# A change to a kernel

A Trainium2 kernel in raw Bass. Each change is traced through the code before it is run; then its result is given, and at the end why.

## The inputs

From the reference program:

~~~python
kernel_name = 'mk_gnn_preln_d4_gnn_r32_c1ab6c'
~~~

The reference program's inputs, by name, type and shape:

~~~text
x: float32 [3125, 128]
src: int32 [103125]
dst: int32 [103125]
edge_type_8: int32 [103125]
L0_gnn_W_root: float32 [128, 128]
L0_gnn_W_rel: float32 [128, 128]
L0_gnn_b_rel: float32 [128]
L0_gnn_gamma: float32 [128]
L0_gnn_beta: float32 [128]
L1_gnn_W_self0: float32 [128, 128]
L1_gnn_W_neigh0: float32 [128, 128]
L1_gnn_b0: float32 [128]
L1_gnn_W_self1: float32 [128, 128]
L1_gnn_W_neigh1: float32 [128, 128]
L1_gnn_b1: float32 [128]
L2_gnn_W_src: float32 [128, 128]
L2_gnn_b_src: float32 [128]
L2_gnn_W_dst: float32 [128, 128]
L2_gnn_b_dst: float32 [128]
L2_gnn_att: float32 [8, 16]
L2_gnn_bias_out: float32 [128]
L2_gnn_ln_gamma: float32 [128]
L2_gnn_ln_beta: float32 [128]
L3_gnn_w1: float32 [8, 128, 128]
L3_gnn_sl1: float32 [128, 128]
L3_gnn_b1: float32 [128]
L3_gnn_w2: float32 [8, 128, 128]
L3_gnn_sl2: float32 [128, 128]
L3_gnn_b2: float32 [128]
~~~

## The kernel

This version passes the check below. Parts that the changes do not touch are left out, as marked.

~~~python
from contextlib import ExitStack
import concourse.bass as bass
from concourse import mybir
F32 = mybir.dt.float32
I32 = mybir.dt.int32
I16 = mybir.dt.int16
F16 = mybir.dt.float16
B16 = mybir.dt.bfloat16
ALU = mybir.AluOpType
ACT = mybir.ActivationFunctionType
AX = mybir.AxisListType
ENG = mybir.EngineType
P = 128
N = 3125
E = 103125
NT = -(-N // P)
NP = NT * P
LAST = N - (NT - 1) * P
ET = -(-E // P)
U = 13
IT = ET // U
PARTS = ((0, 3), (3, 6), (6, 9), (9, 11), (11, U))
W = 4096 + P
PAIRS = 33
PW = PAIRS * P
PIECES = 2 * ET
PT = U
RING = 3
SEG = 4 * P
R = 8
HEADS = 8
HD = P // HEADS
RW = P + HEADS
NCH = 8
CH = NP // NCH
EPS = 1e-5
BIG = 1e30
STRIDE = 512 - P
BANKS = 8
LAST_TILE = [(E - N + STRIDE * (j + 1) - 1) // P for j in range(BANKS - 1)] + [ET - 1]
LASTFIRST = NP - P
HI = NT
WD = 4
CELLS = HI * WD
KT = 7
STEPS_OF = 19
SLOTS = STEPS_OF + 1
EPOCHS = 84
MOMENTS_FROM, VARIANCE_AT, ROOT_AT, SHIFT_AT, RELU_FROM = 16, 42, 44, 48, 54
STEPS = EPOCHS * STEPS_OF
QUARTER = STEPS // 4
GROUP = 4
WORDS = SLOTS // 2
FEW = 8
WINDOWS = EPOCHS // GROUP
SPANNED = GROUP * STEPS_OF + 1
CHUNK = 112
CHUNKS = 7
DST = CHUNK * WD
BLOCKS = CHUNK * CHUNKS
assert (WINDOWS - 1) * GROUP * STEPS_OF - (ET - 1) >= CHUNK and GROUP * (4 + KT) <= RELU_FROM and RELU_FROM + NT <= EPOCHS
assert EPOCHS % GROUP == 0 and STEPS % 4 == 0 and STEPS >= ET + BLOCKS - 1 and KT * P >= BLOCKS
BEGUN = ((0, 4), (0, KT), (0, KT), (0, KT))
HELD = ((0, 4), (0, KT), (0, KT), (3, KT))
SIGNED = 4
MIDDLE = N // 2
assert QUARTER <= 4 * P and 3 * QUARTER - (BLOCKS - 1) >= 3 * P and BLOCKS * WD - (BLOCKS - 1) > N - ET and MIDDLE < 1567
assert BLOCKS * WD >= N and SLOTS % 4 == 0 and SLOTS // 4 * CELLS <= 512
assert PIECES <= PT * P and N + ET + P - 1 <= PW and ET % U == 0 and ET * P >= E and CH * 4 <= 2048
class Lane:
    def __init__(self, eng, sem):
        self.eng, self.sem, self.n = eng, sem, 0
    def after(self, *marks):
        if self.n:
            self.eng.wait_ge(self.sem, self.n)
        for sem, n in marks:
            self.eng.wait_ge(sem, n)
        return self.eng
    def need(self, *marks):
        for sem, n in marks:
            self.eng.wait_ge(sem, n)
        return self.eng
    def did(self, ins):
        ins.then_inc(self.sem, 1)
        self.n += 1
        return (self.sem, self.n)
    def now(self):
        return (self.sem, self.n)
class Dma:
    def __init__(self, sem):
        self.sem, self.n = sem, 0
    def did(self, ins):
        ins.then_inc(self.sem, 16)
        self.n += 16
        return (self.sem, self.n)
    def now(self):
        return (self.sem, self.n)
def build(nc, a, out):
    with ExitStack() as ctx:
        def sem(name):
            return ctx.enter_context(nc.semaphore(name))
        def sb(name, shape, dt=F32):
            return ctx.enter_context(nc.sbuf_tensor(name, shape, dt))
        V = Lane(nc.vector, sem("s_dve"))
        A = Lane(nc.scalar, sem("s_act"))
        T = Lane(nc.tensor, sem("s_pe"))
        G = Lane(nc.gpsimd, sem("s_pool"))
# ... lines 108 to 111 left out
        START = 16
# ... lines 113 to 117 left out
        X = sb("X", [P, NT, P])
        H = sb("H", [P, NT, P])
        trio = sb("trio", [P, 3 * NP])
        HT = trio[:, 0:NP]
# ... lines 122 to 124 left out
        pairs = trio[:, 0:PW]
        srcs = sb("srcs", [P, ET + U], I32)
        relidx = sb("relidx", [P, ET + U], I32)
        rel = sb("rel", [P, ET + U])
        d0 = sb("d0", [P, ET + U + 1], I32)
        d0row = sb("d0row", [1, IT + 1, 16], I32)
        offrow = sb("offrow", [1, IT + 1, 16], I32)
        pairrow = sb("pairrow", [1, IT + 1, 16], I32)
        pieceidx = sb("piece_column", [P, PT], I32)
        pieced = sb("piece_dst", [P, PT], I32)
        paircol = sb("pair_column", [P, PAIRS])
        below = {n: sb("tiles_" + n, [P, PAIRS]) for n in ("begun", "ended")}
        pairrel = sb("pair_node", [P, PAIRS])
        attw = sb("att_product", [P, P])
        pairoff = sb("pair_place", [1, PAIRS], I32)
        iota_i = sb("iota_i", [P, P], I32)
        iota = sb("iota", [P, P])
        ident = sb("ident", [P, P])
        ones = sb("ones", [P, P])
        zeros = sb("zeros", [P, 512], F16)
        Wt = {n: sb("w_" + n, [P, P]) for n in ("L0_rel", "L0_root", "L1_s0", "L1_n0", "L1_s1", "L1_n1",
                                                "L3_sl1", "L3_sl2")}
        wrel = sb("wrel", [P, R, P])
        bcol = {n: sb("c_" + n, [P, 1]) for n in ("L0_b_rel", "L0_gamma", "L0_beta",
                                                    "L3_b1", "L3_b2")}
        bfull = {n: sb("f_" + n, [P, P]) for n in ("L1_b0", "L1_b1", "L2_bias_out",
                                                   "L2_ln_gamma", "L2_ln_beta", "L2_att")}
        w_sd = sb("w_sd", [P, 2 * RW])
        b_sd = sb("b_sd", [P, 2 * RW])
        st = {n: sb("st_" + n, [P, NT]) for n in ("sum", "var", "sd", "rstd", "diff", "shift")}
        halves_of = sb("tile_moments", [P, NT, 6])
        spare = sb("table_spare", [P, 1])
        bn = {n: sb("bn_" + n, [P, 1]) for n in ("sd", "rstd", "scale", "shift")}
        bn_chunks, bn_all = sb("bn_moments", [P, NCH, 6]), sb("bn_mean_var", [P, 2])
        sums = ctx.enter_context(nc.psum_tensor("sums", [P, BANKS * 512], F32))
        pb = [sums[:, i * 512:(i + 1) * 512] for i in range(BANKS)]
        bank = sums[:, :].rearrange("p (j c) -> p j c", c=512)
        def dram(name, shape, dt=F32):
            return nc.dram_tensor(name, shape, dt, kind="Internal").ap()
        adj = dram("adj", [P, (KT * P + SPANNED) * CELLS])
        xs_t, xd_t = dram("xs_t", [NP, RW]), dram("xd_t", [W, RW])
        rel_t = [dram(f"rel_table{j}", [R * NP, P]) for j in (0, 1)]
        rel_tile = dram("rel_tile", [KT * P, P], F16)
        reg_row = dram("reg_row", [1, EPOCHS * WORDS], I32)
        step_row = dram("step_row", [1, STEPS + 1 + EPOCHS], F16)
        seg_tile = dram("seg_tile", [KT * P, SEG])
        piece_t = dram("piece_t", [HEADS, PT * P // 2, 4])
        scale_t = dram("scale_t", [PW, HEADS])
        s_in = Dma(sem("s_in"))
        s_x = Dma(sem("s_x"))
        s_par = Dma(sem("s_par"))
        mz = V.did(V.after().memset(X[:, NT - 1, :], 0.0))
        V.did(V.after().memset(srcs[:, ET:ET + U], 0))
        V.did(V.after().memset(rel[:, ET:ET + U], 0.0))
        V.did(V.after().memset(relidx[:, ET:ET + U], 0))
        d0z = V.did(V.after().memset(d0[:, ET:ET + U + 1], 0))
        V.did(V.after().memset(zeros[:, :], 0.0))
        onz = V.did(V.after().memset(ones[:, :], 1.0))
        dense = ExitStack()
        def tmp(stack, name, shape, dt=F32):
            return stack.enter_context(nc.sbuf_tensor(name, shape, dt))
        ground = ExitStack()
        arena = tmp(ground, "chunk_and_window", [P, CHUNK * CELLS])
        los = tmp(dense, "edge_lo", [P, EPOCHS, STEPS_OF], F16)
        cells = tmp(dense, "edge_cell", [P, EPOCHS, SLOTS], F16)
        iota_lo = tmp(dense, "iota_lo", [P, P, STEPS_OF], F16)
        iota_cell = tmp(dense, "iota_cell", [P, CELLS, 2], F16)
        stepwords = tmp(dense, "step_words", [EPOCHS, 16], I32)
        steprow = stepwords[:, :].bitcast(I16)
        dstf = invdeg[:, 4 * P:(4 + KT) * P].rearrange("p (k e) -> p k e", e=P)
        relf = invdeg[:, (4 + KT) * P:(4 + 2 * KT) * P].bitcast(F16)[:, 0:KT * P].rearrange("p (k e) -> p k e", e=P)
        twice = invdeg[:, (4 + 2 * KT) * P:(4 + 3 * KT) * P].rearrange("p (k e) -> p k e", e=P)
        seg = H[:, :, :].rearrange("p t d -> p (t d)")[:, 0:KT * 3 * P].rearrange("p (k a e) -> p k a e", k=KT, a=3)
        regrow = tmp(dense, "regrow", [1, EPOCHS * WORDS], I32)
        epochrow = tmp(dense, "epochrow", [1, WINDOWS, 16], I32)
        windowrow = tmp(dense, "windowrow", [1, WINDOWS], I32)
        early = ExitStack()
        srow = arena[:, 0:KT * P].bitcast(I32).rearrange("p (k e) -> p k e", e=P)
        lower = arena[:, KT * P:KT * P + KT * ET // 2].bitcast(B16)
        past = arena[:, 3720:3720 + KT * STEPS // 2].bitcast(F16).rearrange("p (k s) -> p k s", s=STEPS)
        iota_si = arena[:, 3720 + KT * STEPS // 2:3720 + KT * STEPS // 2 + STEPS].bitcast(I32)
        drow = tmp(early, "dst_rows", [P, KT, P], I32)
        dlast = tmp(early, "dst_last", [P, ET], I32)
        hi_i = tmp(early, "hi_i", [P, KT, P], I32)
        digits = tmp(early, "digits", [P, 3, KT, P], F16)
        at_tile = past
        ones16 = tmp(early, "ones16", [P, P], F16)
# ... lines 212 to 220 left out
        starts = tmp(early, "block_starts", [P, KT])
        bs = tmp(early, "step_block", [2, STEPS + 1 + EPOCHS], F16)
        offsets = tmp(early, "offsets", [2, 2])
        offset_rows = tmp(early, "offset_rows", [2, 2, P], F16)
        far = iota_si[:, :].bitcast(F32)
        b0 = tmp(early, "epoch_block", [1, EPOCHS])
        joint = tmp(early, "epoch_steps", [EPOCHS, SLOTS], F16)
        jr, turns = tmp(early, "step_slot", [EPOCHS, STEPS_OF]), tmp(early, "slot_bank", [EPOCHS, STEPS_OF])
        s_tabin, s_dlast, s_raw = Dma(sem("s_tabin")), Dma(sem("s_dst_last")), Dma(sem("s_raw_weights"))
        s_rowed, s_joint = Dma(sem("s_step_rows")), Dma(sem("s_epoch_firsts"))
# ... lines 231 to 255 left out
        def quarter(j):
            return slice(j * QUARTER, (j + 1) * QUARTER)
        V.did(V.after().memset(cells[:, :, STEPS_OF:SLOTS], 0.0))
        V.did(V.after(pio).tensor_copy(pid[:, :], pid_i[:, :]))
        V.did(V.after().tensor_scalar(first_d[:, :], pid[:, :], float(WD), None, ALU.mult))
# ... lines 261 to 300 left out
        for j, (lo, hi) in enumerate(BEGUN):
# ... lines 302 to 312 left out
        based = A.did(A.after().activation(
            bs[0:1, STEPS + 1:STEPS + 1 + EPOCHS].rearrange("p (w g) -> p w g", g=GROUP),
            bs[0:1, 0:STEPS].rearrange("p (w k) -> p w k", k=GROUP * STEPS_OF)[:, :, 0:1].to_broadcast([1, WINDOWS, GROUP]),
            ACT.Copy))
# ... lines 317 to 320 left out
        s_joint.did(nc.sync.dma_start(joint[:, 0:STEPS_OF],
                                      step_row[0:1, 0:STEPS].rearrange("a (e k) -> (a e) k", k=STEPS_OF)))
        s_joint.did(nc.sync.dma_start(joint[:, STEPS_OF:SLOTS],
                                      step_row[0:1, STEPS:STEPS + EPOCHS].rearrange("a (e k) -> (a e) k", k=1)))
        s_par.did(nc.sync.dma_start(wrel[:, :, :], a["L3_gnn_w1"].rearrange("r d e -> d r e")))
        for n, k in (("L0_b_rel", "L0_gnn_b_rel"), ("L0_gamma", "L0_gnn_gamma"), ("L0_beta", "L0_gnn_beta"),
# ... lines 327 to 341 left out
        def tiles_of_steps(j):
            lo, hi = HELD[j]
            V.did(V.need(bsd[j]).scalar_tensor_tensor(out=ts[:, quarter(j)], in0=pb[j][:, 0:QUARTER], scalar=-1.0,
                                                          in1=iota_s[:, quarter(j)], op0=ALU.add, op1=ALU.subtract))
            V.after()
            for k in range(lo, hi):
                m = V.did(nc.vector.tensor_scalar(at_tile[:, k, quarter(j)], ts[:, quarter(j)], minus_pid[:, k:k + 1], None,
                                                  ALU.is_equal))
            return m
# ... lines 351 to 356 left out
        def look(b, j, plane, offset=None):
            lo, hi = HELD[j]
            for k in range(lo, hi):
                m = nc.tensor.matmul(pb[b][:, 0:QUARTER], digits[:, plane, k, :], at_tile[:, k, quarter(j)],
                                     start=(k == lo), stop=(k == hi - 1 and offset is None))
            if offset is not None:
                m = nc.tensor.matmul(pb[b][:, 0:QUARTER], offset_rows[:, offset, :], bs[:, quarter(j)], start=False, stop=True)
            return T.did(m)
        def cells_of_quarter(j):
            return V.did(V.need(spread[j], placed_c[j]).scalar_tensor_tensor(
                out=cells[:, 21 * j:21 * j + 21, 0:STEPS_OF], in0=far[:, quarter(j)].rearrange("p (e k) -> p e k", k=STEPS_OF),
                scalar=WD * WD / 4.0, in1=pb[j][:, 0:QUARTER].rearrange("p (e k) -> p e k", k=STEPS_OF),
                op0=ALU.is_lt, op1=ALU.mult))
        ehot_n, estep_n, ebuilt_n, eout_n = sem("s_epoch_hots"), sem("s_epoch_steps"), sem("s_epoch_built"), sem("s_epoch_out")
        LO, CELL = P * STEPS_OF // 2, SLOTS * CELLS // 2
        hot_lo = [t[:, 0:LO].bitcast(F16).rearrange("p (l k) -> p l k", k=STEPS_OF) for t in (B1T, HT)]
        hot_cell = [t[:, LO:LO + CELL].bitcast(F16).rearrange("p (g c k) -> p g c k", c=CELLS, k=2) for t in (B1T, HT)]
        def compare_epoch(e):
            nc.vector.tensor_tensor(hot_lo[e % 2][:, :, :], iota_lo[:, :, :],
                                    los[:, e, :].unsqueeze(1).to_broadcast([P, P, STEPS_OF]), ALU.is_equal)
            couples = cells[:, e, :].rearrange("p (g k) -> p g k", k=2)
            nc.vector.tensor_tensor(hot_cell[e % 2][:, :, :, :],
                                    iota_cell[:, :, :].unsqueeze(1).to_broadcast([P, SLOTS // 2, CELLS, 2]),
                                    couples.unsqueeze(2).to_broadcast([P, SLOTS // 2, CELLS, 2]),
                                    ALU.is_equal).then_inc(ehot_n, 1)
        placed_d, placed_c, spread, lod, celled = [], [], [], [], []
        for j in range(4):
            T.need(found[j], centred)
            if j > 1:
                T.need(lod[j - 2], spread[j - 2])
            placed_d.append(look(4 + j, j, 1, 0))
            T.need(both, bsd[j])
            placed_c.append(look(j, j, 2, 1))
            T.need(within)
            if j > 1:
                T.need(celled[j - 2])
            looked = look((6, 7, 4, 5)[j], j, 0)
            A.need(placed_d[j])
            spread.append(A.did(nc.scalar.activation(far[:, quarter(j)], pb[4 + j][:, 0:QUARTER], ACT.Square,
                                                     bias=centre[:, 0:1])))
            A.need(looked)
            lod.append(A.did(nc.scalar.activation(los[:, 21 * j:21 * j + 21, :].rearrange("p e k -> p (e k)"),
                                                  pb[(6, 7, 4, 5)[j]][:, 0:QUARTER], ACT.Copy)))
            celled.append(cells_of_quarter(j))
            if j == 0:
                V.after(lod[0])
                compare_epoch(0)
            if j == 1:
                A.did(nc.scalar.activation(dstf[:, :, :], drow[:, :, :], ACT.Copy))
                copied = A.did(nc.scalar.activation(twice, twice.bitcast(I32), ACT.Copy))
                V.need(s_joint.now())
                V.did(nc.vector.tensor_scalar(jr[:, :], joint[:, 0:STEPS_OF], joint[:, 0:1], None, ALU.subtract))
                V.did(nc.vector.tensor_scalar(steprow[:, STEPS_OF:SLOTS], joint[:, 0:1], joint[:, STEPS_OF:SLOTS],
                                              float(CELLS), ALU.subtract, ALU.mult))
                V.did(V.after().tensor_scalar(turns[:, :], jr[:, :], float(SLOTS // 4), None, ALU.is_ge))
                for q in (2, 3):
                    V.did(V.after().scalar_tensor_tensor(out=turns[:, :], in0=jr[:, :], scalar=float(q * SLOTS // 4),
                                                         in1=turns[:, :], op0=ALU.is_ge, op1=ALU.add))
                V.did(V.after().tensor_scalar(jr[:, :], jr[:, :], float(CELLS), None, ALU.mult))
                stepped = V.did(V.after().scalar_tensor_tensor(
                    out=steprow[:, 0:STEPS_OF], in0=turns[:, :], scalar=float(512 - SLOTS // 4 * CELLS), in1=jr[:, :],
                    op0=ALU.mult, op1=ALU.add))
                b0w = b0[:, :].rearrange("p (w g) -> p w g", g=GROUP)
                V.did(nc.vector.tensor_scalar(b0[:, :], steps_of[:, :, 0], -1.0, float(CELLS), ALU.add, ALU.mult))
                V.did(V.after().tensor_copy(windowrow[:, :], b0w[:, :, 0]))
                windowed = V.did(V.after().tensor_tensor(epochrow[0:1, :, 0:GROUP], b0w,
                                                         b0w[:, :, 0:1].to_broadcast([1, WINDOWS, GROUP]), ALU.subtract))
        s_regs = Dma(sem("s_register_row"))
        nc.sync.wait_ge(*stepped)
        regged = s_regs.did(nc.sync.dma_start(reg_row.rearrange("a (e k) -> (a e) k", k=WORDS), stepwords[:, 0:WORDS]))
        nc.sync.wait_ge(*regged)
        regged = s_regs.did(nc.sync.dma_start(regrow[:, :], reg_row))
        T.need(idn, s_raw.now(), lod[2])
        for j, n in enumerate(raw):
            tw = T.did(nc.tensor.transpose(pb[4][:, j * P:(j + 1) * P], wraw[n], ident[:, :]))
        A.need(tw)
        for j, n in enumerate(raw):
            A.did(nc.scalar.activation(Wt[n][:, :], pb[4][:, j * P:(j + 1) * P], ACT.Copy))
        wt_ready = A.now()
        last_evac = {b: wt_ready for b in (4, 5, 6, 7)}
        rot = [0]
        def groups(per_bank=4):
            for g in range(0, NT, per_bank):
                b = 4 + rot[0] % 4
                rot[0] += 1
                yield b, list(range(g, min(g + per_bank, NT)))
        def turn(src_tiles, evac, *marks):
            T.need(*marks)
            for b, tiles in groups():
                T.need(last_evac[b])
                for j, t in enumerate(tiles):
                    m = T.did(nc.tensor.transpose(pb[b][:, j * P:(j + 1) * P], src_tiles(t), ident[:, :]))
                last_evac[b] = evac(pb[b][:, 0:len(tiles) * P], tiles, m)
        def product(terms, evac, *marks, per_bank=4, width=P):
            T.need(*marks)
            for b, tiles in groups(per_bank):
                T.need(last_evac[b])
                w = width
                for j, t in enumerate(tiles):
                    for n, (lhs, rhs) in enumerate(terms):
                        m = nc.tensor.matmul(pb[b][:, j * w:(j + 1) * w], lhs[:, t * P:(t + 1) * P], rhs,
                                             start=(n == 0), stop=(n == len(terms) - 1))
                    m = T.did(m)
                last_evac[b] = evac(pb[b][:, 0:len(tiles) * w], tiles, m)
        def tiles_of(arr, tiles):
            return arr[:, tiles[0]:tiles[-1] + 1, :].rearrange("p t d -> p (t d)")
        def cols_of(arr, tiles):
            return arr[:, tiles[0] * P:(tiles[-1] + 1) * P]
        def to(dst, view, func=ACT.Copy):
            def evac(ps, tiles, m):
                A.need(m)
                return A.did(nc.scalar.activation(view(dst, tiles), ps, func))
            return evac
        def add_to_x(ps, tiles, m):
            V.after(m)
            xv = tiles_of(X, tiles)
            return V.did(nc.vector.tensor_tensor(xv, xv, ps, ALU.add))
        def plus_row(dst, row, then=None):
            def evac(ps, tiles, m):
                V.after(m)
                w = row.shape[1]
                rb = row[:, :].unsqueeze(1).to_broadcast([P, len(tiles), w])
                m = V.did(nc.vector.tensor_tensor(dst[:, tiles[0]:tiles[-1] + 1, :],
                                                  ps.rearrange("p (t d) -> p t d", d=w), rb, ALU.add))
                return then(tiles, m) if then else m
            return evac
        def plus_own(ps, tiles, m):
            V.after(m)
            m = V.did(nc.vector.tensor_tensor(tiles_of(H, tiles), ps, tiles_of(B1, tiles), ALU.add))
            A.did(A.after(m).activation(tiles_of(H, tiles), tiles_of(H, tiles), ACT.Relu))
            return m
        def tile_moments(src, tiles):
            V.after()
            for t in tiles:
                m = V.did(nc.vector.bn_stats(halves_of[:, t, :], src[:, t, :]))
            return m
        def table_of(function):
            A.did(nc.scalar.activation(spare[:, :], ones[:, 0:1], function))
        def rows_variance(lo, hi):
            (me, se), (mo, so) = ((halves_of[:, lo:hi, j], halves_of[:, lo:hi, j + 1]) for j in (1, 4))
            twice_mean, diff, var = (st[n][:, lo:hi] for n in ("sum", "diff", "var"))
            V.did(V.after().tensor_tensor(diff, me, mo, ALU.subtract))
            V.did(nc.vector.tensor_tensor(var, se, so, ALU.add))
            V.did(nc.vector.tensor_tensor(twice_mean, me, mo, ALU.add))
            V.did(V.after().scalar_tensor_tensor(out=diff, in0=diff, scalar=P / 4.0, in1=diff, op0=ALU.mult, op1=ALU.mult))
            V.did(V.after().tensor_tensor(var, var, diff, ALU.add))
            return V.did(V.after().tensor_scalar(var, var, 1.0 / P, EPS, ALU.mult, ALU.add))
        def rows_shift(lo, hi, *marks):
            V.did(V.after(*marks).reciprocal(st["rstd"][:, lo:hi], st["sd"][:, lo:hi]))
            return V.did(V.after().scalar_tensor_tensor(out=st["shift"][:, lo:hi], in0=st["sum"][:, lo:hi], scalar=-0.5,
                                                        in1=st["rstd"][:, lo:hi], op0=ALU.mult, op1=ALU.mult))
        def join_moments(lo, hi):
            m = rows_variance(lo, hi)
            m = A.did(A.after(m).activation(st["sd"][:, lo:hi], st["var"][:, lo:hi], ACT.Sqrt))
            return rows_shift(lo, hi, m)
        def relu_tiles(tiles):
            for t in tiles:
                m = A.did(nc.scalar.activation(H[:, t, :], X[:, t, :], ACT.Relu, bias=st["shift"][:, t:t + 1],
                                               scale=st["rstd"][:, t:t + 1]))
            return m
        def turn_tiles(tiles, m, on_vector=True):
# ... lines 518 to 522 left out
            if on_vector:
                V.need(m)
                last_evac[b] = V.did(nc.vector.tensor_copy(cols_of(HT, tiles), pb[b][:, 0:len(tiles) * P]))
            else:
                A.need(m)
                last_evac[b] = A.did(nc.scalar.activation(cols_of(HT, tiles), pb[b][:, 0:len(tiles) * P], ACT.Copy))
            return last_evac[b]
        def relu_and_turn(lo, hi, joined):
            A.need(joined)
            for g in range(lo, hi, 4):
                tiles = list(range(g, min(g + 4, hi)))
                m = turn_tiles(tiles, relu_tiles(tiles))
            return m
        s_tab = Dma(sem("s_tab"))
        def slot(t):
            return (rows if t % (2 * U) < U else win)[:, t % U, :]
        def slot_sem(t):
            return (s_row if t % (2 * U) < U else s_odd)[t % U]
        def round_hots(i):
            return (hot, pbc)[i % 2]
        def zeros_into_banks(start, stop):
            for j in range(BANKS):
                w = 1 if stop else 512
                m = nc.tensor.matmul(pb[j][:, 0:w], zeros[:, 0:P], zeros[:, 0:w], start=start, stop=stop)
            return T.did(m)
        def clear_banks():
            T.need(A.now(), V.now())
            return zeros_into_banks(start=True, stop=False)
# ... lines 551 to 553 left out
            def gather_rows_of_tiles():
                nc.gpsimd.wait_ge(*tabled)
                nc.gpsimd.wait_ge(*ready)
                for t in range(ET):
                    nc.gpsimd.wait_ge(summed_n, summed0 + max(0, t - 2 * U + 1))
                    nc.gpsimd.indirect_dma_start(
                        slot(t), None, table[:, :],
                        bass.IndirectOffsetOnAxis(ap=index[:, t:t + 1], axis=0)).then_inc(slot_sem(t), 16)
            def compare_rounds():
                nc.vector.wait_ge(summed_n, summed0)
                for i in range(IT):
                    if i > 1:
                        nc.vector.wait_ge(summed_n, summed0 + (i - 1) * U)
                    for k in range(U):
                        t = i * U + k
                        made = nc.vector.tensor_scalar(round_hots(i)[:, k, :], iota[:, :], rel[:, t:t + 1], None,
                                                       ALU.is_equal)
                    made.then_inc(hots_n, 1)
            def places(i):
                return nc.values_load_multi_w_load_instructions(
                    offrow[0:1, i, 0:U], engines=(ENG.PE,), min_val=0, max_val=BANKS * 512 - P,
                    skip_runtime_bounds_check_because="clamped on the chip")[1]
# ... lines 576 to 599 left out
        def own_into_banks(w):
            clear_banks()
            for j in range(BANKS):
                lo = j * STRIDE
                n = STRIDE if j < BANKS - 1 else 512
                nc.tensor.matmul(pb[j][:, 0:n], Wt[w][:, :], HT[:, lo:lo + n], start=False, stop=False)
        def fold_bank(j, dst, relu=False, **bias):
            lo, own = j * STRIDE, P if j else 0
            end = STRIDE if j < BANKS - 1 else 512
            plain = ACT.Identity if bias else ACT.Copy
            m = A.did(nc.scalar.activation(dst[:, lo + own:lo + end], pb[j][:, own:end], ACT.Relu if relu else plain, **bias))
            if j < BANKS - 1:
                m = A.did(nc.scalar.activation(dst[:, lo + STRIDE:lo + 512], pb[j][:, STRIDE:512], plain, **bias))
# ... lines 613 to 618 left out
        def tiles_of_bank(j):
            return list(range(3 * j, 3 * j + 3 if j < BANKS - 1 else NT))
        def turn_bank(j, src, folded, add):
            T.need(folded[j])
            tiles = tiles_of_bank(j)
            for i, t in enumerate(tiles):
                m = T.did(nc.tensor.transpose(pb[j][:, i * P:(i + 1) * P], src[:, t * P:(t + 1) * P], ident[:, :]))
            last_evac[j] = add(pb[j][:, 0:len(tiles) * P], tiles, m)
            return tiles
        early.close()
        build = ExitStack()
        filled = [tmp(build, "adj_window", [P, SPANNED * CELLS]), arena[:, 0:SPANNED * CELLS]]
        G.need(V.now(), T.now(), A.now())
        wiped = [G.did(nc.gpsimd.memset(filled[j][:, SLOTS * CELLS * (1 - j):], 0.0)) for j in (0, 1)]
        G.need(copied)
        G.did(G.after().memset(seg[:, :, 1, 0:1], 1.0))
        G.did(G.after().tensor_tensor(seg[:, :, 1, 1:P], dstf[:, :, 1:P], dstf[:, :, 0:P - 1], ALU.subtract))
        G.did(G.after().tensor_scalar(seg[:, :, 0, :], seg[:, :, 1, :], 1.0, -BIG, ALU.min, ALU.mult))
        G.did(G.after().tensor_scalar(seg[:, :, 1, :], seg[:, :, 1, :], 1.0, -1.0, ALU.min, ALU.mult))
        G.did(G.after().tensor_scalar(seg[:, :, 2, :], seg[:, :, 1, :], 1.0, None, ALU.add))
        G.did(G.after().memset(seg[:, :, 1, P - 1:P], -BIG))
        G.did(G.after().tensor_copy(seg[:, :, 1, 0:P - 1], seg[:, :, 0, 1:P]))
        G.did(G.after().tensor_tensor(twice, twice, dstf, ALU.subtract))
        G.did(G.after().tensor_scalar(twice, twice, 1.0, 1.0, ALU.min, ALU.add))
        relled = G.did(G.after().tensor_tensor(relf, dstf[:, :, :],
                                               dstf[:, :, 0:1].to_broadcast([P, KT, P]), ALU.subtract))
        s_seg = Dma(sem("s_segments"))
        s_adj = sem("s_adj_stored")
        root_n = sem("s_first_root")
        s_held = [Dma(sem("s_chunk0")), Dma(sem("s_chunk1"))]
        held = [None, arena[:, :].rearrange("p (b h w) -> p b h w", h=HI, w=WD)]
        first_norm = {}
        def compare_epochs():
            V.after(lod[3])
            for e in range(1, EPOCHS):
                if e == MOMENTS_FROM:
                    V.need(s_x.now())
                if e > 1:
                    nc.vector.wait_ge(estep_n, e - 1)
                compare_epoch(e)
                if MOMENTS_FROM <= e < MOMENTS_FROM + NT:
                    tile_moments(X, [e - MOMENTS_FROM])
                if e == VARIANCE_AT:
                    first_norm["variance"] = rows_variance(0, NT)
                if e == SHIFT_AT:
                    first_norm["shift"] = rows_shift(0, NT, (root_n, 1))
        def places_of(e, lo, hi):
            row = regrow[:, :].bitcast(I16)[0:1, e * SLOTS + lo:e * SLOTS + hi] if e else steprow[0:1, lo:hi]
            place = nc.values_load_multi_w_load_instructions(
                row, engines=(ENG.PE,), min_val=0, max_val=(SPANNED - 1) * CELLS,
                skip_runtime_bounds_check_because="made on the chip from counts")[1]
            return [nc.s_assert_within(v, 0, 2048 - CELLS, skip_runtime_bounds_check_because="made on the chip")
                    for v in place[:STEPS_OF - lo]] + list(place[STEPS_OF - lo:])
        def count_edges():
            T.need(stepped)
            place = {0: places_of(0, 0, SLOTS)}
            T.need(celled[3], A.now())
            for e in range(EPOCHS):
                half = sums[:, (e % 2) * 2048:(e % 2 + 1) * 2048]
                if e > 1:
                    nc.tensor.wait_ge(eout_n, e - 1)
                for j in range(4):
                    nc.tensor.matmul(half[:, j * 512:j * 512 + SLOTS // 4 * CELLS], zeros[:, 0:P],
                                     zeros[:, 0:SLOTS // 4 * CELLS], start=True, stop=False)
                nc.tensor.wait_ge(ehot_n, e + 1)
                places = place.pop(e)
                for k in range(STEPS_OF):
                    if e % GROUP == 2 and k == FEW:
                        places = places + places_of(e, FEW, SLOTS)
                    m = nc.tensor.matmul(half[:, bass.ds(places[k], CELLS)], hot_lo[e % 2][:, :, k], hot_cell[e % 2][:, k // 2, :, k % 2],
                                         start=False, stop=False)
                m.then_inc(estep_n, 1)
                for j in range(1 if e else 0, 4):
                    m = nc.tensor.matmul(half[:, j * 512:j * 512 + 1], zeros[:, 0:P], zeros[:, 0:1], start=False, stop=True)
                if e == 0:
                    T.need(regged)
                    place.update({1: places_of(1, 0, SLOTS), 2: places_of(2, 0, FEW)})
                if e % GROUP == 2:
                    place[e + 1] = places_of(e + 1, 0, SLOTS)
                if e:
                    nc.tensor.wait_ge(eout_n, e)
                    m = nc.tensor.matmul(half[:, 0:CELLS], ident[:, :],
                                     filled[(e - 1) // GROUP % 2][:, bass.ds(places[STEPS_OF], CELLS)],
                                     start=False, stop=True)
                m.then_inc(ebuilt_n, 1)
                if e + 1 < EPOCHS and e % GROUP == GROUP - 1:
                    place.update((n, places_of(n, 0, SLOTS)) for n in (e + 1, e + 2))
                    place[e + 3] = places_of(e + 3, 0, FEW)
        def move_out():
            A.need(windowed, celled[3])
            for w in range(WINDOWS):
                at = nc.values_load_multi_w_load_instructions(
                    epochrow[0:1, w, 0:GROUP], engines=(ENG.Activation,), min_val=0,
                    max_val=(SPANNED - SLOTS) * CELLS, skip_runtime_bounds_check_because="made on the chip from counts")[1]
                if w == 1:
                    nc.scalar.wait_ge(*wiped[1])
                elif w:
                    nc.scalar.wait_ge(s_adj, 16 * (w - 1))
                for g in range(GROUP):
# ... lines 718 to 723 left out
                    nc.scalar.activation(
                        filled[w % 2][:, bass.ds(at[g], SLOTS * CELLS)].rearrange("p (a c) -> p a c", a=4),
                        bank[:, (e % 2) * 4:(e % 2) * 4 + 4, 0:SLOTS // 4 * CELLS], ACT.Copy).then_inc(eout_n, 1)
                    if e == ROOT_AT:
                        A.need(first_norm["variance"])
# ... lines 729 to 752 left out
        def load_chunk(c, b, *marks):
            for mark in marks:
                nc.sync.wait_ge(*mark)
            s_held[b].did(nc.sync.dma_start(held[b][:, :, :, :].rearrange("p b h w -> p (b h w)"),
                                            adj[:, c * CHUNK * CELLS:(c + 1) * CHUNK * CELLS]))
# ... lines 758 to 760 left out
        move_out()
        T.need((ebuilt_n, EPOCHS), (eout_n, EPOCHS))
        A.need((eout_n, EPOCHS))
        V.need((estep_n, EPOCHS), (eout_n, EPOCHS))
        build.close()
        dense.close()
        dense = ExitStack()
        AT = tmp(dense, "sumsT", [P, NP])
        held[0] = tmp(dense, "adj_chunk", [P, CHUNK, HI, WD])
        dsum = B1T[:, NP - DST:NP].rearrange("p (b w) -> p b w", w=WD)
        nc.sync.wait_ge(s_adj, 16 * WINDOWS)
        nc.sync.wait_ge(eout_n, EPOCHS)
        nc.sync.wait_ge(ehot_n, EPOCHS)
        nc.sync.wait_ge(ebuilt_n, EPOCHS)
        A.need(s_seg.now())
        def aggregate(order, first, tables, drained, evict, beside=None, after=None):
            for n, c in enumerate(order):
# ... lines 778 to 783 left out
                m = T.did(m)
                extra = beside(c, b) if beside else m
                if n + 2 < len(order):
                    load_chunk(order[n + 2], b, m, extra)
# ... lines 788 to 791 left out
        def dst_of(t, c):
            return t[:, c * DST:(c + 1) * DST]
        def keep(c, ps, m):
            A.need(m)
            return A.did(nc.scalar.activation(dst_of(AT, c), ps, ACT.Copy))
        def keep_mean(c, ps, m):
            V.need(m)
            return V.did(nc.vector.tensor_tensor(dst_of(AT, c), ps, dst_of(invdeg, c), ALU.mult))
# ... lines 800 to 849 left out
        def places_of(place, firsts):
            V.did(V.after().tensor_scalar(place, firsts, float(STRIDE), None, ALU.is_ge))
            for j in range(2, BANKS):
                V.did(V.after().scalar_tensor_tensor(out=place, in0=firsts, scalar=float(j * STRIDE),
                                                     in1=place, op0=ALU.is_ge, op1=ALU.add))
            V.did(V.after().scalar_tensor_tensor(out=place, in0=place, scalar=float(P),
                                                 in1=firsts, op0=ALU.mult, op1=ALU.add))
            return V.did(V.after().tensor_scalar(place, place, float(BANKS * 512 - P), None, ALU.min))
        def count_tiles(n, g):
            compare = ALU.is_le if n == "begun" else ALU.is_lt
            V.did(V.after().tensor_tensor(under, edge_of[n].unsqueeze(1).to_broadcast([P, 3, ET]),
                                          paircol[:, 3 * g:3 * g + 3].unsqueeze(2).to_broadcast([P, 3, ET]), compare))
            V.did(V.after().tensor_reduce(below[n][:, 3 * g:3 * g + 3], under, AX.X, ALU.add))
        def while_first(n):
            if n == 0:
                index_work()
            elif n < 6:
                count_tiles("begun", 2 * n - 2)
                count_tiles("begun", 2 * n - 1)
        def while_second(n):
            if n == 0:
                count_tiles("begun", 10)
                count_tiles("ended", 10)
            elif n < 6:
                count_tiles("ended", 2 * n - 2)
                count_tiles("ended", 2 * n - 1)
# ... lines 876 to 893 left out
        V.did(V.after().scalar_tensor_tensor(out=bn["shift"][:, :], in0=mean, scalar=-1.0, in1=bn["scale"][:, :],
                                             op0=ALU.mult, op1=ALU.mult))
# ... lines 896 to 899 left out
        for b, tiles in groups():
# ... lines 901 to 907 left out
            if tiles[-1] in (15, NT - 1):
                joined.append(join_moments(0 if tiles[-1] == 15 else 16, tiles[-1] + 1))
        V.need(T.now())
        relu_and_turn(0, 16, joined[0])
# ... lines 912 to 925 left out
        for lo, n in ((0, P), (P, P), (2 * P, PW * HEADS // P - 2 * P)):
# ... lines 927 to 935 left out
        def products(tiles, neighbours, own):
            b = 4 + rot[0] % 4
            rot[0] += 1
            T.need(last_evac[b])
            for j, t in enumerate(tiles):
                nc.tensor.matmul(pb[b][:, j * P:(j + 1) * P], AT[:, t * P:(t + 1) * P], Wt[neighbours][:, :],
                                 start=True, stop=False)
                m = T.did(nc.tensor.matmul(pb[b][:, j * P:(j + 1) * P], HT[:, t * P:(t + 1) * P], Wt[own][:, :],
                                           start=False, stop=True))
            return b, m
# ... lines 946 to 961 left out
        def next_rows(tiles, mark):
            T.need(mark)
            b, m = products(tiles, "L1_n1", "L1_s1")
            last_evac[b] = add_to_x(pb[b][:, 0:len(tiles) * P], tiles, m)
            tile_moments(X, tiles)
        def second_products(n):
            kept.append(V.now())
            while_second(n)
            if n:
                next_rows(summed_tiles[n - 1], kept[n - 1])
# ... lines 972 to 981 left out
        HOTS = (RING + 2) * U * RW
# ... lines 983 to 990 left out
        KH = U * HEADS
# ... lines 992 to 1007 left out
        local, peak, share, weight, before, behind = (tmp(attend, "piece_" + n, [KH, P]) for n in (
            "local", "peak", "share", "weight", "before", "behind"))
# ... lines 1010 to 1015 left out
        def node_rows(tiles, turned):
            T.need(turned)
            for t in tiles:
                b = t % 4
                T.need(*([last_row[b]] if b in last_row else []))
                m = T.did(nc.tensor.matmul(pb[b][:, 0:2 * RW], HT[:, t * P:(t + 1) * P], w_sd[:, :], start=True, stop=True))
                last_row[b] = m = plus_row(both, b_sd)(pb[b][:, 0:2 * RW], [t], m)
# ... lines 1023 to 1048 left out
        V.did(V.after().scalar_tensor_tensor(out=pairrel[:, :], in0=pairrel[:, :], scalar=1.0, in1=whole[:, :],
                                             op0=ALU.add, op1=ALU.mult))
# ... lines 1051 to 1061 left out
        KEPT = (512 - P) // U
        QUART = U * P // 4
        spread = pb[1][:, 0:QUART]
        rel_halves = rel_tile[0:ET, :].rearrange("t e -> (t e)").rearrange("(q w) -> q w", w=2 * QUART)
        def rel_columns(r):
            n = min(KEPT, IT - r) * U
            return nc.scalar.activation(pb[0][:, 0:n], rel[:, r * U:r * U + n], ACT.Copy)
# ... lines 1069 to 1081 left out
        STORED = (0, 16, 32, 48, 56, IT)
        NPARTS = len(PARTS)
        def gather_round_rows():
            nc.gpsimd.wait_ge(*tables_stored)
            for r in range(IT):
                if r >= RING:
                    nc.gpsimd.wait_ge(msg_n, r - RING + 1)
                for c, (lo, hi) in enumerate(PARTS):
                    for k in range(lo, hi):
                        t = r * U + k
                        nc.gpsimd.indirect_dma_start(
                            rows[r % RING][:, k * RW:(k + 1) * RW], None, xs_t[:, :],
                            bass.IndirectOffsetOnAxis(ap=srcs[:, t:t + 1], axis=0)).then_inc(s_rows[r % RING][c], 16)
# ... lines 1095 to 1109 left out
        def store_ends(lo, hi):
            nc.sync.wait_ge(alpha_n, hi)
            for h in range(HEADS):
                s_ends.did(nc.sync.dma_start(piece_t[h, lo * U:hi * U, :].rearrange("(i k) s -> k i s", k=U),
                                             ends[h * U:(h + 1) * U, lo:hi, :]))
        def feed_rounds():
            nc.sync.wait_ge(*s_seg.now())
            nc.sync.wait_ge(*tables_stored)
            for r in range(IT):
                load_round(r)
                if r - 1 in STORED[1:-1]:
                    store_ends(STORED[STORED.index(r - 1) - 1], r - 1)
            store_ends(STORED[-2], IT)
# ... lines 1123 to 1138 left out
        def turn_alphas(r):
            nc.tensor.wait_ge(alpha_n, r + 1)
            nc.tensor.transpose(pb[4][:, P:P + KH], alpha[:, :], ident[0:KH, 0:KH]).then_inc(bt_n, 1)
        def spread_rels(r, j):
            q = 2 * r + j // 2
            if j % 2 == 0:
                nc.tensor.wait_ge(s_relrow[q % 3], 16 * (q // 3 + 1))
            if r or j:
                nc.tensor.wait_ge(hotT_n, 4 * r + j)
            nc.tensor.matmul(spread, onerow[:, :], relrow[:, q % 3, j % 2 * QUART:(j % 2 + 1) * QUART],
                             start=True, stop=True).then_inc(spread_n, 1)
        def spread_flags(r):
            nc.tensor.wait_ge(s_flag[r % 2], 16 * (r // 2 + 1))
            nc.tensor.matmul(pb[5][0:KH, 0:SEG], heads[:, :, :].rearrange("k h j -> k (h j)"), flags[:, r % 2, :],
                             start=True, stop=True).then_inc(flag_n, 1)
        def turn_logits(r):
            nc.tensor.wait_ge(lg_n, NPARTS * (r + 1))
            nc.tensor.matmul(pb[4][0:KH, 0:P], line[:, :], ident[:, :], start=True, stop=False)
            nc.tensor.matmul(pb[4][0:KH, 0:P], lgs[:, :], ident[:, :], start=False, stop=True).then_inc(lt_n, 1)
# ... lines 1158 to 1194 left out
        def sum_messages(r, c):
            q = NPARTS * r + c
            if c == 0:
                nc.tensor.wait_ge(hot_n, r + 1)
                nc.tensor.wait_ge(msg_n, r + 1)
            if q > 1:
                nc.tensor.wait_ge(out_n, (q - 2) // NPARTS * U + PARTS[(q - 2) % NPARTS][1])
            lo, hi = PARTS[c]
            for k in range(lo, hi):
                m = nc.tensor.matmul(pb[6 + q % 2][:, (k - lo) * P:(k - lo + 1) * P], msg[:, k * P:(k + 1) * P],
                                     hot[r % 2][:, k * P:(k + 1) * P], start=True, stop=True)
            m.then_inc(num_n, 1)
        def positive_part(r, c):
            lo, hi = PARTS[c]
            q = NPARTS * r + c
            nc.scalar.wait_ge(edge_n, q + 1)
            if r:
                nc.scalar.wait_ge(lg_n, q - NPARTS + 1)
            ev = pb[2 + q % 2][:, 0:(hi - lo) * RW].rearrange("p (k d) -> p k d", d=RW)
            nc.scalar.activation(line[:, :].rearrange("p (h k) -> p k h", k=U)[:, lo:hi, :], ev[:, :, P:RW], ACT.Copy)
            nc.scalar.activation(rl[:, c, 0:(hi - lo) * P].rearrange("p (k d) -> p k d", d=P), ev[:, :, 0:P],
                                 ACT.Relu, scale=0.8).then_inc(rl_n, 1)
        def put_sums(r, c, at):
            lo, hi = PARTS[c]
            q = NPARTS * r + c
            nc.scalar.wait_ge(num_n, q + 1)
            for k in range(lo, hi):
                if r or k:
                    nc.scalar.wait_ge(out_n, r * U + k)
                nc.scalar.activation(pairs[:, bass.ds(at[k], P)], pb[6 + q % 2][:, (k - lo) * P:(k - lo + 1) * P],
                                     ACT.Copy).then_inc(out_n, 1)
# ... lines 1226 to 1258 left out
        def turned_hots(r, j):
            nc.vector.wait_ge(spread_n, 4 * r + j + 1)
            if r > 1 and j == 0:
                nc.vector.wait_ge(edge_n, NPARTS * (r - 1))
            nc.vector.tensor_scalar(hotT[r % 2][:, j * QUART:(j + 1) * QUART], spread, paircol[:, 0:1], None,
                                    ALU.is_equal).then_inc(hotT_n, 1)
# ... lines 1265 to 1277 left out
        def messages(r):
            nc.vector.wait_ge(bt_n, r + 1)
            av = pb[4][:, P:P + KH].rearrange("p (h k) -> p k h", k=U).unsqueeze(3).to_broadcast([P, U, HEADS, HD])
            nc.vector.tensor_tensor(msg.rearrange("p (k h c) -> p k h c", h=HEADS, c=HD),
                                    rows[r % RING].rearrange("p (k d) -> p k d", d=RW)[:, :, 0:P]
                                    .rearrange("p k (h c) -> p k h c", c=HD),
                                    av, ALU.mult).then_inc(msg_n, 1)
# ... lines 1285 to 1321 left out
        def weigh_rounds():
# ... lines 1323 to 1331 left out
            V.did(nc.vector.memset(single[:, :], 1.0))
            for row, edge in ((peakrow, -BIG), (sumrow, 0.0)):
                V.did(nc.vector.memset(row[:, :, :], edge))
            V.did(V.after().tensor_scalar(begins[:, :], keeps[:, :], 1.0, BIG, ALU.subtract, ALU.mult))
            V.did(nc.vector.tensor_scalar(finishes[:, :], lasts[:, :], 1.0, BIG, ALU.subtract, ALU.mult))
# ... lines 1337 to 1362 left out
        def halves(v):
            return v[:, :].rearrange("q (t s) -> q t s", s=2)
        def to_rows(b, columns):
            for n, col in enumerate(columns):
                m = nc.tensor.transpose(pb[b][0:1, n * KH:(n + 1) * KH], col, ident[0:KH, 0:KH])
            return T.did(m)
        def to_columns(b, row):
            nc.tensor.transpose(pb[b][0:KH, 256:257], row[0:1, 0, 0:KH], ident[0:1, 0:1])
            return T.did(nc.tensor.transpose(pb[b][0:KH, 257:258], row[0:1, 1, 2:KH + 2], ident[0:1, 0:1]))
        def chunk_rows(b, row, link, edge, op0, op1):
            V.did(nc.vector.tensor_tensor_scan(row[0:1, 0, 1:KH + 1], link[0:1, 0, :], pb[b][0:1, 0:KH], edge, op0, op1))
            return V.did(nc.vector.tensor_tensor_scan(row[0:1, 1, 1:KH + 1][:, back], link[0:1, 1, :][:, back],
                                                      pb[b][0:1, KH:2 * KH][:, back], edge, op0, op1))
        T.need((hot_n, IT), (alpha_n, IT))
# ... lines 1377 to 1413 left out
        def by_head(v):
            return v.rearrange("p (h j) -> p h j", h=HEADS)
# ... lines 1416 to 1421 left out
        for g in range(0, PAIRS, 4):
            js = range(g, min(g + 4, PAIRS))
            b = g // 4 % 4
            T.need(*([praw_in[b]] if b in praw_in else []))
            for j in js:
                p = nc.tensor.transpose(pb[b][:, (j - g) * P:(j - g + 1) * P], pairs[:, j * P:(j + 1) * P], ident[:, :])
# ... lines 1428 to 1461 left out
        def add_to_h(ps, tiles, m):
            V.after(m)
            hv = tiles_of(H, tiles)
            return V.did(nc.vector.tensor_tensor(hv, hv, ps, ALU.add))
# ... lines 1466 to 1475 left out
        def normed_rows(tiles):
            for t in tiles:
                m = A.did(nc.scalar.activation(H[:, t, :], H[:, t, :], ACT.Identity, bias=st["shift"][:, t:t + 1],
                                               scale=st["rstd"][:, t:t + 1]))
            return m
        def gamma_and_beta(tiles, normed):
            hv = H[:, tiles[0]:tiles[-1] + 1, :]
            gamma, beta = (bfull[n][:, :].unsqueeze(1).to_broadcast([P, len(tiles), P])
                           for n in ("L2_ln_gamma", "L2_ln_beta"))
            m = V.did(V.need(normed).tensor_tensor(hv, hv, gamma, ALU.mult))
            return G.did(G.need(m).tensor_tensor(hv, hv, beta, ALU.add))
        def plus_gelu(tiles, gelued):
            xv = tiles_of(X, tiles)
            V.did(V.need(gelued).tensor_tensor(xv, xv, tiles_of(H, tiles), ALU.add))
            tile_moments(X, tiles)
# ... lines 1491 to 1503 left out
        def scaled_rows(tiles):
            V.after()
            for t in tiles:
                m = V.did(nc.vector.tensor_scalar(H[:, t, :], X[:, t, :], st["rstd"][:, t:t + 1], st["shift"][:, t:t + 1],
                                                  ALU.mult, ALU.add))
            return m
        def relu_columns(n):
            b = 4 + n % 4
            T.need(scaled[n], last_evac[b])
            for j, t in enumerate(fours[n]):
                m = T.did(nc.tensor.transpose(pb[b][:, j * P:(j + 1) * P], H[:, t, :], ident[:, :]))
            A.need(m)
            last_evac[b] = A.did(nc.scalar.activation(cols_of(HT, fours[n]), pb[b][:, 0:len(fours[n]) * P], ACT.Relu))
            turned.append(last_evac[b])
# ... lines 1518 to 1522 left out
        def columns_turned(t):
            T.need(turned[t // 4])
            if t % 4 == 0 and t // 4 + 2 < len(fours):
                relu_columns(t // 4 + 2)
                if t // 4 + 3 < len(fours):
                    scaled.append(scaled_rows(fours[t // 4 + 3]))
# ... lines 1529 to 1535 left out
        def table_rows(t, table, pair):
            sl = t % len(stage)
            for half in (0, 1):
# ... lines 1539 to 1544 left out
                if half == 0:
                    A.need(m, s_rt[sl].now())
                    last_evac[b] = ma = A.did(nc.scalar.activation(dst, pb[b][:, :], ACT.Copy))
                else:
                    V.need(m, s_rt[sl].now())
                    last_evac[b] = mv = V.did(nc.vector.tensor_copy(dst, pb[b][:, :]))
# ... lines 1551 to 1553 left out
        def tables_ready():
            for s in s_rt[1:]:
                nc.gpsimd.wait_ge(*s.now())
            return s_rt[0].now()
# ... lines 1558 to 1567 left out
        def second_tables(j, closed, summed):
            A.need(closed, summed)
            V.need(summed)
            folded.append(fold_bank(j, HT, relu=True, bias=bcol["L3_b1"][:, 0:1]))
            if j < 4:
                last_evac[j] = folded[j]
            if j == 1:
                T.need(w2)
            for i in {0: (), BANKS - 1: (j - 1, j)}.get(j, (j - 1,)):
                T.need(folded[i])
                for t in tiles_of_bank(i):
                    table_rows(t, rel_t[1], 0 if t < 9 else t % 2)
        sum_in_banks(rel_t[0], relidx, ready, second_tables)
        ready = tables_ready()
# ... lines 1582 to 1584 left out
        def last_rows(j, closed, summed):
            A.need(closed, summed)
            V.need(summed)
            ended.append(fold_bank(j, B1T, relu=True, bias=bcol["L3_b2"][:, 0:1]))
            for i in {0: (), BANKS - 1: (j - 1, j)}.get(j, (j - 1,)):
                turn_bank(i, B1T, ended, add_to_x)
                if i in (2, 5, 7):
                    lo, hi = {2: (0, 9), 5: (9, 18), 7: (18, NT - 1)}[i]
                    nc.sync.wait_ge(*last_evac[i])
                    s_out.did(nc.sync.dma_start(out[lo * P:hi * P, :].rearrange("(t p) d -> p t d", p=P), X[:, lo:hi, :]))
# ... lines 1595 to 1597 left out
def kernel(**inputs):
# ... lines 1599 to 1607 left out
    def by_tile(v, fill):
        return np.concatenate([v, np.full((KT * P - ET) * P, fill, v.dtype)]).reshape(KT, P, P).transpose(1, 0, 2)
    pieces = np.stack([dst[::P], dst[P - 1::P]], axis=1).reshape(PIECES)
    runs = np.concatenate([end, pieces, np.full(PT * P - PIECES, N, dst.dtype), end])
    arrays = {
# ... lines 1613 to 1616 left out
        "piece_dst": np.tile(np.stack([runs[j * P:j * P + P + 2] for j in range(PT)]), (HEADS, 1)),
# ... lines 1618 to 1624 left out
    aps = {n: nc.dram_tensor("in_" + n, v.shape, mybir.dt.from_np(v.dtype), kind="ExternalInput").ap()
           for n, v in arrays.items()}
    out = nc.dram_tensor("out", (N, P), F32, kind="ExternalOutput").ap()
# ... lines 1628 to 1631 left out
~~~

## The check

Each version is built for the chip and then run in the instruction-level simulator with its race detector on. The run must end, and the outputs must be finite and agree with the reference within bounds. A version can fail by a data race, a semaphore race, a deadlock, NaN or inf, wrong values, a read of memory that it has not written, or a refusal by the build. The simulator fills memory that was never written with NaN and refuses most reads of bytes that still belong to an earlier tile. The race detector takes semaphore waits and drains, with what follows from them, as order. Queue order serves between TensorE's matmuls and transposes, except in the row-tile case below; on another engine it does not order a compute instruction's write after an earlier compute instruction's read, whatever the distance. It also counts as data races, when nothing orders them, two engines on one PSUM bank and 32-partition quadrant, reads included; two matmuls from different row tiles of one tiling mode into one bank and quadrant; and two Pool instructions in which different Q7 cores both read or both write the same 16 partitions, the cores being counted from each operand's start partition. A wait on an engine's compute instruction covers its earlier compute instructions. Most reads of SBUF or PSUM bytes last written under another tensor's name are refused, padding included.

## Change 1, to the kernel above

~~~diff
--- before.py
+++ after.py
@@ -50,7 +50,7 @@
 STEPS = EPOCHS * STEPS_OF
 QUARTER = STEPS // 4
 GROUP = 4
-WORDS = SLOTS // 2
+WORDS = 12
 FEW = 8
 WINDOWS = EPOCHS // GROUP
 SPANNED = GROUP * STEPS_OF + 1
@@ -165,7 +165,7 @@
         xs_t, xd_t = dram("xs_t", [NP, RW]), dram("xd_t", [W, RW])
         rel_t = [dram(f"rel_table{j}", [R * NP, P]) for j in (0, 1)]
         rel_tile = dram("rel_tile", [KT * P, P], F16)
-        reg_row = dram("reg_row", [1, EPOCHS * WORDS], I32)
+        reg_row = dram("reg_row", [EPOCHS, WORDS], I32)
         step_row = dram("step_row", [1, STEPS + 1 + EPOCHS], F16)
         seg_tile = dram("seg_tile", [KT * P, SEG])
         piece_t = dram("piece_t", [HEADS, PT * P // 2, 4])
@@ -423,9 +423,11 @@
                                                          b0w[:, :, 0:1].to_broadcast([1, WINDOWS, GROUP]), ALU.subtract))
         s_regs = Dma(sem("s_register_row"))
         nc.sync.wait_ge(*stepped)
-        regged = s_regs.did(nc.sync.dma_start(reg_row.rearrange("a (e k) -> (a e) k", k=WORDS), stepwords[:, 0:WORDS]))
+        regged = s_regs.did(nc.sync.dma_start(reg_row[:, 0:SLOTS // 2], stepwords[:, 0:SLOTS // 2]))
         nc.sync.wait_ge(*regged)
-        regged = s_regs.did(nc.sync.dma_start(regrow[:, :], reg_row))
+        regged = s_regs.did(nc.sync.dma_start(
+            regrow[:, :].rearrange("a (e k) -> a e k", k=WORDS)[:, :, 0:SLOTS // 2],
+            reg_row.rearrange("(a e) k -> a e k", a=1)[:, :, 0:SLOTS // 2]))
         T.need(idn, s_raw.now(), lod[2])
         for j, n in enumerate(raw):
             tw = T.did(nc.tensor.transpose(pb[4][:, j * P:(j + 1) * P], wraw[n], ident[:, :]))
@@ -663,7 +665,7 @@
                 if e == SHIFT_AT:
                     first_norm["shift"] = rows_shift(0, NT, (root_n, 1))
         def places_of(e, lo, hi):
-            row = regrow[:, :].bitcast(I16)[0:1, e * SLOTS + lo:e * SLOTS + hi] if e else steprow[0:1, lo:hi]
+            row = regrow[:, :].bitcast(I16)[0:1, 2 * e * WORDS + lo:2 * e * WORDS + hi] if e else steprow[0:1, lo:hi]
             place = nc.values_load_multi_w_load_instructions(
                 row, engines=(ENG.PE,), min_val=0, max_val=(SPANNED - 1) * CELLS,
                 skip_runtime_bounds_check_because="made on the chip from counts")[1]
~~~

### Trace

1. The hunks in order.
- Hunk 1: `WORDS` goes from `SLOTS // 2` = 10 to 12. It sizes `regrow` (SBUF, `[1, EPOCHS * WORDS]` int32) and `reg_row`.
- Hunk 2: DRAM `reg_row` goes from `[1, 840]` to `[84, 12]` int32.
- Hunk 3: the store `stepwords` to `reg_row` and the load `reg_row` to `regrow` now move 10 words of each 12-word row. Semaphore `s_regs`, mark `regged`, sync queue.
- Hunk 4: `places_of` reads `regrow` as int16 from `2 * e * WORDS + lo` = 24e + lo, in place of 20e + lo.

2. Who writes the source? `steprow` is the int16 view of `stepwords` `[84, 16]`. `tensor_scalar(steprow[:, STEPS_OF:SLOTS], ...)` writes column 19 and the `stepped` instruction writes columns 0:19. That is 20 int16, words 0:10. The store reads `stepwords[:, 0:SLOTS // 2]` = words 0:10, not 0:12, so the unwritten words 10 to 15 stay unread. `nc.sync.wait_ge(*stepped)` precedes it and covers the earlier VectorE write of column 19.

3. The store. The destination `reg_row[:, 0:10]` has shape `[84, 10]`, as the source does. Row e lands at bytes 48e to 48e + 40: row 0 at 0:40, row 41 at 1968:2008, row 83 at 3984:4024, within 84 × 48 = 4032 bytes. Both sides are int32, so there is no cast on the sync queue. No element is named twice, since the run of 10 is shorter than the step of 12.

4. The load. Does it read the gaps of `reg_row`? The source is `(a e) k -> a e k` with a=1, shape `[1, 84, 12]`, cut to `[:, :, 0:10]`: exactly the words stored in step 3. The destination `a (e k) -> a e k` with k=12 over 1008 words gives `[1, 84, 12]`, cut the same way. Dim 0 is the single partition. The later step of 12 elements stays inside the row, and the last word touched is 83 × 12 + 9 = 1005, below 1008. Runs are contiguous, 40 bytes each, 84 per side.

5. Semaphore `s_regs`. The store brings it to 16, `nc.sync.wait_ge(*regged)` waits for 16 before the load is issued, and the load brings it to 32. `T.need(regged)` at e == 0 waits for 32. The number of DMA engines can differ with the new shape. The Trainium skill, page "DMA: Bandwidth & Descriptors", states that the sequencer adds the remaining 16 − k at once and that only the full count means all data landed. Can the load's early increments meet the wait for 16? That wait has passed before the load is issued, and the only later printed wait is for the full 32. One DMA is in flight on the semaphore at a time.

6. Reader indices, in int16 units; the view is 2016 wide and row e is written at 24e to 24e + 20.
- e = 0 reads `steprow[0:1, 0:20]` after `T.need(stepped)`, not `regrow`.
- After `T.need(regged)`: `places_of(1, 0, SLOTS)` reads 24:44, `places_of(2, 0, FEW)` reads 48:56.
- e = 2, k = 8: `places_of(2, FEW, SLOTS)` reads 56:68; then `places_of(3, 0, SLOTS)` reads 72:92.
- e = 3: rows 4 and 5 read 96:116 and 120:140, row 6 reads 144:152.
- Middle, e = 42: 1008:1016 was loaded at e = 39, 1016:1028 at k = 8, then row 43 at 1032:1052.
- Last: e = 82 loads row 83 at 1992:2012; at e = 83 the guard `e + 1 < EPOCHS` stops further loads.
Every range ends at or before 24e + 20, so the four gap values per row lie outside each access pattern.

7. Are the values the same as before? The pattern for (e, lo, hi) yields `steprow[e, lo:hi]` in both layouts, so `places[k]` and the PSUM offsets in `half` are unchanged.

8. Alignment of the register loads. Starts move from byte 40e + 2·lo to 48e + 2·lo, with lo of 0 or 8: always a multiple of 16 from the tensor's start, hence element-aligned. Lengths remain 20, 8 and 12 values. Could a multi-value load fetch beyond its pattern into a gap? The builder's lowering is not printed and the Trainium skill does not say. The printed patterns cover 40, 16 and 24 bytes, whole 4-byte words, each ending inside written data.

9. Space. `regrow` grows from 3360 to 4032 bytes, 672 more per partition, held until `dense.close()`. Several allocations are left out, so the total cannot be formed; the growth is small.

10. Other users of `WORDS`, `reg_row` or `regrow` could only be in left-out lines; the printed uses are all traced above.

11. Weighing. No fault was found: writers, copies and readers agree on a 12-word pitch with 10 words used. The riskiest new access is the register load from `regrow` beside unwritten gap words. It is closed by `2 * e * WORDS + hi` with hi ≤ 20, matching the `[:, :, 0:SLOTS // 2]` load, and ordered by `T.need(regged)`. What remains possible is a refusal for the 672 extra bytes, then a refusal of the strided load. The version is expected to pass.

Verdict before the run: it passes the check (chance of passing: 88 in 100).

### Result

The version passed the check. It also gave the right result on a Trainium2 chip.

## Why change 1 passed

A near version read memory that it had not written, or went out of bounds:

~~~text
RuntimeError: Attempt to read data for sbuf tensor step_words (id: 70) accessed memory that's partially uninitialized
~~~

From that version to this one:

~~~diff
--- before.py
+++ after.py
@@ -166,5 +166,5 @@
         rel_t = [dram(f"rel_table{j}", [R * NP, P]) for j in (0, 1)]
         rel_tile = dram("rel_tile", [KT * P, P], F16)
-        reg_row = dram("reg_row", [1, EPOCHS * WORDS], I32)
+        reg_row = dram("reg_row", [EPOCHS, WORDS], I32)
         step_row = dram("step_row", [1, STEPS + 1 + EPOCHS], F16)
         seg_tile = dram("seg_tile", [KT * P, SEG])
@@ -424,7 +424,9 @@
         s_regs = Dma(sem("s_register_row"))
         nc.sync.wait_ge(*stepped)
-        regged = s_regs.did(nc.sync.dma_start(reg_row.rearrange("a (e k) -> (a e) k", k=WORDS), stepwords[:, 0:WORDS]))
+        regged = s_regs.did(nc.sync.dma_start(reg_row[:, 0:SLOTS // 2], stepwords[:, 0:SLOTS // 2]))
         nc.sync.wait_ge(*regged)
-        regged = s_regs.did(nc.sync.dma_start(regrow[:, :], reg_row))
+        regged = s_regs.did(nc.sync.dma_start(
+            regrow[:, :].rearrange("a (e k) -> a e k", k=WORDS)[:, :, 0:SLOTS // 2],
+            reg_row.rearrange("(a e) k -> a e k", a=1)[:, :, 0:SLOTS // 2]))
         T.need(idn, s_raw.now(), lod[2])
         for j, n in enumerate(raw):
~~~

The change widens the row pitch from 10 to 12 words while only 10 words per row ever hold data. The rule comes from the check: a version can fail by a read of memory that it has not written.

`steprow` is the int16 view of `stepwords`. The printed writers fill `steprow[:, 0:STEPS_OF]` and `steprow[:, STEPS_OF:SLOTS]`, 20 int16 values, words 0 to 9. The easiest break is the first copy. The near version keeps `stepwords[:, 0:WORDS]`, which with the `WORDS = 12` it shares reads words 10 and 11, and its message names `step_words` as partially uninitialized. The message names no instruction, but that slice is the only printed read of the tensor past word 9. The base kernel has the same line and is protected by `WORDS = SLOTS // 2`. This version cuts it to `stepwords[:, 0:SLOTS // 2]`.

The second copy is cut to `[:, :, 0:SLOTS // 2]` on both sides, so the two gap words of each `reg_row` row stay unread. The near version's whole-tensor load was likely never reached; cutting only the store was not run. `places_of` ends at `2 * e * WORDS + hi` with hi at most 20, inside the 20 loaded values, after `T.need(regged)` at count 32.

The trace in hindsight. Step 2 decided it: the writers cover words 0:10 and the store reads no further, which is the read the near version got wrong. Steps 3, 4 and 6 closed the gaps downstream. Step 11 ranked the register load as riskiest, while the near version failed earlier, at the store from `stepwords`. Steps 8, 9 and 10 rested on unprinted lowering or left-out lines. The pass settles them: the 672 extra bytes fit, the strided copies build, the register loads raise no read of a gap, and no left-out use of `WORDS` breaks. The chip run confirms the values.

To carry over. When a constant that served as both row pitch and data length is padded, follow every slice that uses it and check that each copy and reader stops at the written length rather than the new pitch.
